# A change to a kernel

A Trainium2 kernel in raw Bass. Each change is traced through the code before it is run; then its result is given, and at the end why.

## The inputs

The reference program's inputs, by name, type and shape:

~~~text
L0_attn_a_hidden_states: float32 [2, 512, 256]
L0_attn_a_x_proj_w: float32 [48, 256]
L0_attn_a_dt_proj_w: float32 [256, 16]
L0_attn_a_dt_proj_b: float32 [256]
L0_attn_a_A_log: float32 [256, 16]
L0_attn_a_D: float32 [256]
L0_attn_b_gamma: float32 [256]
L0_attn_b_Wq: float32 [256, 2048]
L0_attn_b_Wkv: float32 [256, 256]
L0_attn_b_Wo: float32 [2048, 256]
L0_ffn_gate_w: float32 [16, 256]
L0_ffn_Wg: float32 [16, 256, 128]
L0_ffn_Wu: float32 [16, 256, 128]
L0_ffn_Wd: float32 [16, 128, 256]
L0_ffn_sWg: float32 [256, 256]
L0_ffn_sWu: float32 [256, 256]
L0_ffn_sWd: float32 [256, 256]
L1_attn_a_Wq: float32 [2048, 256]
L1_attn_a_Wk: float32 [512, 256]
L1_attn_a_Wv: float32 [512, 256]
L1_attn_a_Wo: float32 [256, 2048]
L1_attn_b_wq: float32 [256, 2048]
L1_attn_b_wk: float32 [256, 2048]
L1_attn_b_wv: float32 [256, 2048]
L1_attn_b_wo: float32 [2048, 256]
L1_ffn_gate_w: float32 [64, 256]
L1_ffn_w_gate: float32 [64, 256, 176]
L1_ffn_w_up: float32 [64, 256, 176]
L1_ffn_w_down: float32 [64, 176, 256]
L1_ffn_sw_gate: float32 [256, 352]
L1_ffn_sw_up: float32 [256, 352]
L1_ffn_sw_down: float32 [352, 256]
~~~

## The kernel

This version passes the check below. Parts that the changes do not touch are left out, as marked.

~~~python
from contextlib import ExitStack
import concourse.bass as bass
from concourse import mybir
F32 = mybir.dt.float32
BF16 = mybir.dt.bfloat16
F32R = mybir.dt.float32r
ALU = mybir.AluOpType
ACT = mybir.ActivationFunctionType
AX = mybir.AxisListType
P = 128
T, H = 1024, 256
SEQ = 512
NSEQ = T // SEQ
NT, NC = T // P, H // P
EPS = 1e-5
HEADS = 16
N_STATE, DT_RANK = 16, 16
# ... lines 18 to 21 left out
NE1, TOP1, FF1 = 64, 6, 176
CAP = 32
HF1 = FF1 // 2
GE = P // CAP
# ... lines 26 to 30 left out
        self.sem = nc.alloc_semaphore(f"{name}_{nc.next_id()}")
# ... lines 32 to 36 left out
def wait(eng, count, n, i=0, per=0):
    if isinstance(i, int):
        n += i * per
        if n > 0:
            eng.wait_ge(count.sem, n + count.prime)
    else:
        assert n + count.prime > 0, (count.sem, n)
        eng.wait_ge(count.sem, i * per + (n + count.prime))
# ... lines 45 to 49 left out
        self.g, self.turn, self.gamma, self.split = g, turn, gamma, split
        self.rounds = 2 if again else 1
        self.stats, self.moments, self.rooted, self.over, self.normed, self.turned = (
            Count(nc, n) for n in ("stats", "moments", "rooted", "over", "normed", "turned"))
# ... lines 54 to 62 left out
    def wait_xn(self, eng):
        eng.wait_ge(self.normed.sem, NT * self.rounds)
    def vector(self, dve):
        g, half = self.g, NT // 2
# ... lines 67 to 94 left out
        src, dst = self.turn[:, c, s * SEQ:(s + 1) * SEQ], self.g.xt[:, c, s * SEQ:(s + 1) * SEQ]
# ... lines 96 to 104 left out
        g, half = self.g, NT // 2
# ... lines 106 to 122 left out
        g, half = self.g, NT // 2
# ... lines 124 to 159 left out
        norm = Norm(nc, g, wide)
# ... lines 161 to 167 left out
            sp.dma_start(pick1[:, :], d["pick"]).then_inc(c["loaded"].sem, 16)
# ... lines 169 to 205 left out
            pe.sem_inc(c["summed"].sem, c["summed"].prime)
            pe.wait_ge(c["split"].sem, 1)
# ... lines 208 to 225 left out
                    last.then_inc(c["summed"].sem, 1)
# ... lines 227 to 241 left out
                last.then_inc(c["turned"].sem, 1)
# ... lines 243 to 298 left out
            dve.tensor_copy(stack[2 * HALF:A3, :], rest[2 * HALF:A3, :]).then_inc(c["split"].sem, 1)
# ... lines 300 to 336 left out
                dve.wait_ge(c["turned"].sem, t + 2)
# ... lines 338 to 340 left out
def mixture(nc, g, d):
# ... lines 342 to 369 left out
    ):
        norm = Norm(nc, g, outs[:, :, :].rearrange("p (c a) h -> p c (a h)", c=NC), split=True)
# ... lines 372 to 383 left out
            pe.sem_inc(c["down"].sem, c["down"].prime)
            pe.sem_inc(c["inner"].sem, c["inner"].prime)
# ... lines 386 to 408 left out
                    last.then_inc(c["inner"].sem, 1)
# ... lines 410 to 422 left out
                        last.then_inc(c["down"].sem, 1)
# ... lines 424 to 490 left out
        def _(dve):
# ... lines 492 to 500 left out
            def inner_low(i, n, s):
                wait(dve, c["high"], 2 * n + s + 1, i, 4)
                cut = slice(s * SEQ, (s + 1) * SEQ)
                dve.tensor_tensor(inner_lo[:, n % 2, cut], inner[:, s, :], inner_hi[:, n % 2, cut].bitcast(F32),
                                  ALU.subtract).then_inc(c["low"].sem, 1)
            def add(i, n, half):
                for t in range(4 * half, 4 * half + 4):
                    if t % 4 == 0:
                        wait(dve, c["down"], 2 * n + t // 4 + 1, i, 4)
# ... lines 510 to 516 left out
            own = [0]
            def link(op):
                own[0] += 1
                op.then_inc(c["own"].sem, 1)
                dve.wait_ge(c["own"].sem, own[0])
# ... lines 522 to 555 left out
def attention(nc, g, d, name, kv_every, window, gamma=None, again=False):
    UNITS = HEADS * NSEQ
    U = 4 if kv_every == 4 else 2
    BODY = U * NSEQ
    LOOPS = HEADS // U - 1
    KVSLOTS = 2 if kv_every == 1 else 1
    NQ = SEQ // P
    groups = [[0, 1], [2, 3]] if window else [[0, 1], [2], [3]]
    NG = len(groups)
    keys = [list(range(max(0, t - 1) if window else 0, t + 1)) for t in range(NQ)]
    cols, psum_col, width = [], [], []
    for gr in groups:
        at = 0
# ... lines 569 to 576 left out
    def before(m, kind):
        if m < 0 and kv_every < HEADS:
            return before(m + BODY, kind) - before(BODY, kind)
        if m < 0:
            return m + NSEQ if kind == "rope" else NSEQ
        kv = sum(has_kv(j) for j in range(m))
        return kv if kind == "v" else m + kv
    per_rope = BODY if kv_every == HEADS else before(BODY, "rope")
    per_v = 0 if kv_every == HEADS else before(BODY, "v")
    c = {n: Count(nc, n, p) for n, p in (
# ... lines 587 to 594 stand in the diff
    with ExitStack() as ctx:
        def sb(name, shape, dtype):
            return ctx.enter_context(sbuf(nc, name, shape, dtype))
        wo = sb("wo", [P, 2, H], F32)
# ... lines 599 to 604 left out
        wk_hi = sb("wk_hi", [P, KVSLOTS, NC, P], F32R)
        wk_lo = sb("wk_lo", [P, KVSLOTS, NC, P], F32R)
# ... lines 607 to 617 stand in the diff
        sums = sb("sums", [P, NSEQ, NQ], F32)
        recip = sb("recip", [P, NSEQ, NQ], F32)
        o = sb("o", [P, HEADS, T], F32)
        banks = ctx.enter_context(psum(nc, "banks", [P, 8, SEQ], F32))
        block = ctx.enter_context(nc.Block())
        norm = Norm(nc, g, banks[:, 0:4, :].rearrange("p (c s) n -> p c (s n)", c=NC), gamma=gamma, again=again,
                    split=True)
# ... lines 625 to 635 stand in the diff
            return c["pt_" + mover[gi]], n * len(own) + own.index(gi) + 1, BODY * len(own)
        @block.sync
        def _(sp):
# ... lines 639 to 641 left out
            def load(i, h):
                at = bass.ds(i * U + h, 1) if not isinstance(i, int) else slice(i * U + h, i * U + h + 1)
# ... lines 644 to 646 left out
                wait(sp, c["wo_low"], h - 1, i, U)
                sp.dma_start(wo[:, h % 2:h % 2 + 1, :], d[name + "_o"][:, at, :]).then_inc(wo_full[h % 2].sem, 16)
                if has_kv(NSEQ * h) and kv_every < HEADS:
                    kvh = h // kv_every
                    at = bass.ds(i * (U // kv_every) + kvh, 1)
                    wait(sp, c["vproj"], NSEQ * (kvh + 1 - KVSLOTS), i, per_v)
# ... lines 653 to 662 left out
        def _(pe):
# ... lines 664 to 666 left out
            norm.wait_parts(pe)
            pe.wait_ge(c["ready"].sem, 1)
            def rope_unit(i, m, which):
                s = m % NSEQ
                r = before(m, "rope") + which
                wait(pe, c["cosed"], r - 1, i, per_rope)
                if which == 0:
                    h = m // NSEQ
                    wait(pe, c["wq_low"], h + 1, i, U)
                    hi, lo = wq_hi[:, h % 2], wq_lo[:, h % 2]
                else:
                    kvh = m // NSEQ // kv_every
                    wait(pe, c["wk_low"], kvh + 1, i, U // kv_every)
                    hi, lo = wk_hi[:, kvh % KVSLOTS], wk_lo[:, kvh % KVSLOTS]
                cut = slice(s * SEQ, (s + 1) * SEQ)
# ... lines 682 to 685 left out
                last.then_inc(c["proj"].sem, 1)
            def value_unit(i, m):
# ... lines 688 to 690 left out
                wait(pe, c["vkept"], before(m, "v"), i, per_v)
                if not VBANK:
                    wait(pe, c["okept"], m - 1, i, BODY)
                for t in range(NQ):
                    for kc in range(NC):
                        last = pe.matmul(v_bank[:, t * P:(t + 1) * P],
                                         g.xt[:, kc, s * SEQ + t * P:s * SEQ + (t + 1) * P],
                                         wkv[:, kvh % KVSLOTS, 1, kc, :], start=(kc == 0), stop=(kc == NC - 1))
                last.then_inc(c["vproj"].sem, 1)
            def score(i, m, gi):
# ... lines 701 to 719 stand in the diff
                at = 0
                for t in groups[gi]:
                    for x in range(len(keys[t])):
                        last = pe.transpose(t_bank[(NG * n + gi) % 2][:, at:at + P],
                                            prob[:, s, cols[t] + x * P:cols[t] + (x + 1) * P], g.ident[:, :])
                        at += P
                last.then_inc(c["turned"].sem, 1)
            def sum_values(i, n):
                s = n % NSEQ
                for e in ("v", "a"):
                    own = [j for j in range(NG) if mover[j] == e]
                    wait(pe, c["pt_" + e], (n + 1) * len(own), i, BODY * len(own))
                wait(pe, c["okept"], n, i, BODY)
                wait(pe, c["vkept"], before(n + 1, "v"), i, per_v)
                if not VBANK:
                    m = min(n + 2, UNITS - i * BODY) if isinstance(i, int) else n + 2
                    wait(pe, c["vkept"], before(m, "v"), i, per_v)
# ... lines 737 to 742 left out
            def slot(i, n):
                static = isinstance(i, int)
                live = lambda m: not static or 0 <= i * BODY + m < UNITS
                kv = lambda m: has_kv(m) and (kv_every < HEADS or static and i * BODY + m < NSEQ)
# ... lines 747 to 766 left out
            for u in range(2 * NT):
                t, half = u // 2, u % 2
                wait(pe, c["wo_low"], HEADS)
                wait(pe, c["o_low"], u + 1)
                to = banks[:, t // 2, (t % 2) * H:(t % 2 + 1) * H]
                for h in range(WO):
                    o_hi, o_lo = (part[:, half, h, :] for part in o_stage)
                    hi, lo = (w[:, half * WO + h, :] for w in (wo_hi, wo_lo))
# ... lines 775 to 782 left out
        def move_turned(eng, i, n, gi):
            s = n % NSEQ
            wait(eng, c["turned"], NG * n + gi + 1, i, NG * BODY)
            wait(eng, c["values"], n - 1, i, BODY)
            at = 0
            for t in groups[gi]:
                m = len(keys[t])
                src = t_bank[(NG * n + gi) % 2][:, at:at + m * P].rearrange("p (k q) -> p k q", q=P)
                dst = pt[:, s, keys[t][0]:keys[t][-1] + 1, t * P:(t + 1) * P]
                if mover[gi] == "v":
                    last = eng.tensor_copy(dst, src)
                else:
                    last = eng.activation(dst, src, ACT.Copy)
                at += m * P
# ... lines 797 to 803 stand in the diff
                wait(act, wq_full[h % 2], 16 * (h // 2) + 16, i, 16 * U // 2)
                wait(act, c["proj"], before(m - 3, "rope") + 1, i, per_rope)
                act.activation(wq_hi[:, h % 2], wq[:, h % 2], ACT.Copy).then_inc(c["wq_high"].sem, 1)
# ... lines 807 to 809 left out
                if has_kv(m) and (kv_every < HEADS or m == 0):
                    kvh = h // kv_every
                    wait(act, kv_full[kvh % KVSLOTS], 16 * (kvh // KVSLOTS) + 16, i, 16 * (U // kv_every) // KVSLOTS)
                    wait(act, c["proj"], before((kvh - KVSLOTS) * kv_every * NSEQ + 1, "rope") + 2, i, per_rope)
                    act.activation(wk_hi[:, kvh % KVSLOTS], wkv[:, kvh % KVSLOTS, 0], ACT.Copy) \
                        .then_inc(c["wk_high"].sem, 1)
            def swap_halves(i, m, which):
                r = before(m, "rope") + which
                wait(act, c["proj"], r + 1, i, per_rope)
                wait(act, c["rotated"], r - 1, i, per_rope)
# ... lines 820 to 825 stand in the diff
                wait(act, c["turned"], NG * (m - 2) + gi + 1, i, NG * BODY)
                for t in groups[gi]:
                    n = len(keys[t]) * P
                    last = act.activation(prob[:, s, cols[t]:cols[t] + n], s_bank[gi][:, psum_col[t]:psum_col[t] + n],
                                          ACT.Exp, bias=peak[:, s, t:t + 1], accum_out=sums[:, s, t:t + 1])
                last.then_inc(c["expd"].sem, 1)
            def slot(i, n):
                static = isinstance(i, int)
                live = lambda m: not static or 0 <= i * BODY + m < UNITS
                kv = lambda m: has_kv(m) and (kv_every < HEADS or static and i * BODY + m < NSEQ)
                if n % NSEQ == 0 and live(n + 4):
                    weights_high(i, n + 4)
                for gi in range(NG):
                    if gi == NG - 1 and live(n):
# ... lines 840 to 845 stand in the diff
                        swap_halves(i, n + 3, 1)
                if live(n):
# ... lines 848 to 850 left out
                    at = bass.ds(i * U + h, 1) if not static else slice(i * U + h, i * U + h + 1)
                    act.activation(o[:, at, s * SEQ:(s + 1) * SEQ].rearrange("p a n -> p (a n)"), o_bank,
                                   ACT.Copy).then_inc(c["okept"].sem, 1)
                if live(n + 2) and kv(n + 2):
                    m = n + 2
                    wait(act, c["vproj"], before(m, "v") + 1, i, per_v)
                    wait(act, c["values"], m - 1, i, BODY)
                    act.activation(v[:, m % NSEQ].rearrange("p t n -> p (t n)"), v_bank, ACT.Copy) \
                        .then_inc(c["vkept"].sem, 1)
            def o_high(u):
                wait(act, c["proj"], before(BODY, "rope") + LOOPS * per_rope)
                wait(act, c["okept"], UNITS - 1 if u < NT else UNITS)
                wait(act, c["o_used"], u - 1)
                act.activation(o_stage[0][:, u % 2], o_half(u), ACT.Copy).then_inc(c["o_high"].sem, 1)
# ... lines 865 to 879 left out
        def _(dve):
            norm.vector(dve)
# ... lines 882 to 888 stand in the diff
                wait(dve, c["scores"], NG * m + gi + 1, i, NG * BODY)
                wait(dve, c["expd"], NG * (m - 2) + gi + 1, i, NG * BODY)
                for t in groups[gi]:
                    last = dve.reduce_max(peak[:, s, t:t + 1],
                                          s_bank[gi][:, psum_col[t]:psum_col[t] + len(keys[t]) * P],
                                          axis=AX.X, negate=True)
                last.then_inc(c["peak"].sem, 1)
            def recips(i, m, gi):
                s = m % NSEQ
# ... lines 898 to 907 stand in the diff
                    .then_inc(c["sined"].sem, 1)
            def slot(i, n):
                static = isinstance(i, int)
                live = lambda m: not static or 0 <= i * BODY + m < UNITS
                kv = lambda m: has_kv(m) and (kv_every < HEADS or static and i * BODY + m < NSEQ)
                for gi in range(NG):
# ... lines 914 to 916 left out
                            recips(i, n + 1, gi - 1)
                    if live(n) and mover[gi] == "v":
# ... lines 919 to 924 stand in the diff
                        rotate(i, n + 3, 1)
                if n % NSEQ == 0 and live(n + 4):
                    out_low(i, n + 4)
            def out_low(i, m):
                h = m // NSEQ
                wait(dve, c["wo_high"], h + 1, i, U)
                dve.tensor_tensor(wo_lo[:, head_at(i, h), :], wo[:, h % 2:h % 2 + 1, :],
                                  wo_hi[:, head_at(i, h), :].bitcast(F32), ALU.subtract).then_inc(c["wo_low"].sem, 1)
# ... lines 933 to 947 left out
            def add_out(pair):
                dve.wait_ge(c["o_used"].sem, 4 * (pair + 1))
# ... lines 950 to 957 left out
        def _(pool):
            for n in ("rotated", "wq_low", "wk_low"):
                pool.sem_inc(c[n].sem, c[n].prime)
            def weights_low(i, m):
                h = m // NSEQ
                wait(pool, c["wq_high"], h + 1, i, U)
                pool.tensor_tensor(wq_lo[:, h % 2], wq[:, h % 2], wq_hi[:, h % 2].bitcast(F32), ALU.subtract) \
                    .then_inc(c["wq_low"].sem, 1)
                if has_kv(m) and (kv_every < HEADS or m == 0):
                    kvh = h // kv_every
                    k = kvh % KVSLOTS
                    wait(pool, c["wk_high"], kvh + 1, i, U // kv_every)
                    pool.tensor_tensor(wk_lo[:, k], wkv[:, k, 0], wk_hi[:, k].bitcast(F32), ALU.subtract) \
                        .then_inc(c["wk_low"].sem, 1)
            def norms(i, m, gi):
                s = m % NSEQ
                wait(pool, c["recip"], NG * m + gi + 1, i, NG * BODY)
                pool.sem_inc(c["turns"].sem, 1)
                for t in groups[gi]:
                    part = prob[:, s, cols[t]:cols[t] + len(keys[t]) * P]
# ... lines 978 to 989 stand in the diff
                live = lambda m: not static or 0 <= i * BODY + m < UNITS
                kv = lambda m: has_kv(m) and (kv_every < HEADS or static and i * BODY + m < NSEQ)
# ... lines 992 to 998 stand in the diff
                    if kv(n + 3):
                        rotated(i, n + 3, 1)
# ... lines 1001 to 1008 left out
    finish(nc, [*c.values(), *norm.counts])
def capacity_mixture(nc, g, d):
    c = {n: Count(nc, n, p) for n, p in (
        ("loaded", 0), ("own_v", 0), ("logits", 0), ("shared_w", 0), ("peak", 0), ("expd", 0), ("masked", 0),
# ... lines 1013 to 1019 stand in the diff
    SENTINEL = 2.0
    BODY = 2
    LOOPS = NG1 // BODY - 1
    with ExitStack() as ctx:
        def sb(name, shape, dtype):
            return ctx.enter_context(sbuf(nc, name, shape, dtype))
# ... lines 1026 to 1028 left out
        slot1 = sb("slot1", [P, CAP], F32)
        own = sb("own", [P, GE * 3], F32)
        peak = sb("peak", [P, NT], F32)
# ... lines 1032 to 1035 left out
        maskb = sb("maskb", [P, NT, NE1], BF16)
        prior = sb("prior", [P, NT, NE1], BF16)
        place = sb("place", [P, NT, NE1], F32)
# ... lines 1039 to 1046 stand in the diff
        shinner = sb("shinner", [P, 2, SEQ], F32)
        shin_hi = sb("shin_hi", [P, NSH, T], F32R)
        shin_lo = sb("shin_lo", [P, NSH, T], F32R)
# ... lines 1050 to 1057 stand in the diff
        acted = sb("acted", [P, FF1], F32)
        actt = sb("actt", [HF1, 2, P], F32)
        y = sb("y", [P, H], F32)
        yparts = sb("yparts", [P, 2, 2, H], F32R)
# ... lines 1062 to 1069 stand in the diff
        b_sh = acc[:, :, :].rearrange("p (b s) h -> p b (s h)", s=2)
        @block.sync
        def _(sp):
            for to, name in ((router[:, :, :], "router1"), (ranks1[:, :], "before"), (slot1[:, :], "slot1"),
# ... lines 1074 to 1077 left out
            with sp.Fori(0, NG1 // BODY) as i:
                for k in range(BODY):
                    at = bass.ds(BODY * i + k, 1)
                    wait(sp, c["inner"], k - 1, i, BODY)
                    sp.dma_start(wgu[:, k], d["w1_gu"][at].rearrange("o p e c n -> p (o e) c n")) \
                        .then_inc(gu_full[k].sem, 16)
                    wait(sp, c["down"], k - 1, i, BODY)
                    sp.dma_start(wd[:, k], d["w1_d"][at].rearrange("o p e c n -> p (o e) c n")) \
                        .then_inc(d_full[k].sem, 16)
        def live(i, m):
# ... lines 1088 to 1094 stand in the diff
            pe.wait_ge(c["loaded"].sem, 64)
            for t in range(NT):
                for kc in range(NC):
                    last = pe.matmul(banks[:, 0, t * NE1:(t + 1) * NE1], g.xt[:, kc, t * P:(t + 1) * P],
# ... lines 1099 to 1107 left out
            norm.wait_parts(pe)
            pe.wait_ge(c["sw_low"].sem, 1)
            for j in range(NSH):
                for s in range(NSEQ):
# ... lines 1112 to 1115 left out
                    cut, col = slice(s * SEQ, (s + 1) * SEQ), slice(j * P, (j + 1) * P)
                    for which in range(2):
                        to = b_sh[:, (n % 2) * 2 + which, :]
                        for kc in range(NC):
                            hi, lo = shgu_hi[:, which, kc, col], shgu_lo[:, which, kc, col]
# ... lines 1121 to 1126 left out
            for t in range(NT):
                if t % (NT // NSEQ) == 0:
                    wait(pe, c["slow"], (NSH - 1) * NSEQ + t // (NT // NSEQ) + 1)
                cut = slice(t * P, (t + 1) * P)
                for j in range(NSH):
                    pe.matmul(acc[:, t, :], shin_hi[:, j, cut], shd_hi[:, j, :],
                              start=(j == 0 and t % 2 == 0), stop=True, skip_group_check=True)
                    pe.matmul(acc[:, t, :], shin_hi[:, j, cut], shd_lo[:, j, :], start=False, stop=True,
                              skip_group_check=True)
# ... lines 1136 to 1157 stand in the diff
                for j in range(4):
                    t = 4 * half + j
                    last = pe.matmul(b_spread[:, j * P:(j + 1) * P], pick[:, k, t, :], g.identb[:, :],
                                     start=True, stop=True)
                last.then_inc(c[f"spread{half}"].sem, 1)
# ... lines 1163 to 1173 stand in the diff
            def turn(i, n):
                wait(pe, c["acted"], n + 1, i, BODY)
                wait(pe, c["split"], n, i, BODY)
                for j in range(2):
                    last = pe.transpose(b_turn[:, j * P:(j + 1) * P], acted[:, j * HF1:(j + 1) * HF1], g.ident[:, :])
                last.then_inc(c["turned"].sem, 1)
            def down(i, n):
# ... lines 1181 to 1188 left out
                last.then_inc(c["down"].sem, 1)
            def sum_up(i, n):
                k = n % 2
                wait(pe, c["split"], n + 1, i, BODY)
                wait(pe, c["kept0"], n + 1, i, BODY)
                wait(pe, c["kept1"], n + 1, i, BODY)
                for t in range(NT):
                    for part in range(2):
                        last = pe.matmul(acc[:, t, :], pickt[:, k, t * P:(t + 1) * P], yparts[:, k, part, :],
# ... lines 1198 to 1207 stand in the diff
                    spread(i, n + 1, 0)
# ... lines 1209 to 1214 stand in the diff
            slot(0, -1)
            slot(0, 0)
            slot(0, 1)
# ... lines 1218 to 1223 left out
        def _(act):
# ... lines 1225 to 1227 left out
            act.wait_ge(c["peak"].sem, 1)
# ... lines 1229 to 1231 left out
            last.then_inc(c["expd"].sem, 1)
            for n in range(NSH * NSEQ + 1):
                if n < NSH * NSEQ:
# ... lines 1235 to 1260 stand in the diff
                        .then_inc(c["moved"].sem, 1)
                if live(i, n + 1):
                    m = n + 1
                    wait(act, c["spread1"], m + 1, i, BODY)
                    wait(act, c["summed"], m - 1, i, BODY)
                    act.activation(pickt[:, m % 2, SEQ:T], b_spread, ACT.Copy).then_inc(c["kept1"].sem, 1)
# ... lines 1267 to 1275 left out
        def _(pool):
            pool.wait_ge(c["shared_w"].sem, 32)
            for n, (w, hi, lo) in enumerate(((shgu, shgu_hi, shgu_lo), (shd, shd_hi, shd_lo))):
                w, hi, lo = (a[tuple([slice(None)] * len(a.shape))] for a in (w, hi, lo))
                pool.tensor_copy(hi, w).then_inc(c["sw_high"].sem, 1)
                pool.wait_ge(c["sw_high"].sem, n + 1)
                pool.tensor_tensor(lo, w, hi.bitcast(F32), ALU.subtract).then_inc(c["sw_low"].sem, 1)
            for n in range(NSH * NSEQ):
                pool.wait_ge(c["shigh"].sem, n + 1)
                j, s = n // NSEQ, n % NSEQ
                cut = slice(s * SEQ, (s + 1) * SEQ)
                pool.tensor_tensor(shin_lo[:, j, cut], shinner[:, n % 2, :], shin_hi[:, j, cut].bitcast(F32),
# ... lines 1288 to 1294 stand in the diff
                done[0] += 1
                op.then_inc(c["own_v"].sem, 1)
                dve.wait_ge(c["own_v"].sem, done[0])
            norm.vector(dve)
            norm.wait_xn(dve)
# ... lines 1300 to 1304 left out
            dve.reduce_max(peak[:, :], banks[:, 0, :].rearrange("p (t e) -> p t e", t=NT), axis=AX.X, negate=True) \
                .then_inc(c["peak"].sem, 1)
            dve.wait_ge(c["expd"].sem, 1)
# ... lines 1308 to 1324 left out
            op.then_inc(c["masked"].sem, 1)
            def shared_product(n):
                dve.wait_ge(c["ssilu"].sem, n + 1)
# ... lines 1328 to 1341 stand in the diff
            shared_product(2)
            link(dve.tensor_copy(wpart[:, :, :], wrest[:, :, :]))
# ... lines 1344 to 1348 left out
            link(dve.tensor_scalar(place[:, :, :].rearrange("p t e -> p (t e)"), banks[:, 1, :], 1.0, 2.0 * CAP,
                                   ALU.add, ALU.min))
# ... lines 1351 to 1357 stand in the diff
                at = bass.ds((BODY * i + m) * GE, GE) if not isinstance(i, int) \
                    else slice((BODY * i + m) * GE, (BODY * i + m + 1) * GE)
                dve.tensor_tensor(pick[:, m % 2].rearrange("p t (e s) -> p t e s", s=CAP),
# ... lines 1361 to 1376 stand in the diff
                    dve.tensor_tensor(acted[:, :], silu[:, :], b_inner[:, FF1:2 * FF1], ALU.mult) \
                        .then_inc(c["acted"].sem, 1)
                if live(i, n + 1):
                    m = n + 1
# ... lines 1381 to 1386 stand in the diff
                    k = n % 2
                    wait(dve, c["down"], n + 1, i, BODY)
                    wait(dve, c["sloted"], n + 1, i, BODY)
                    wait(dve, c["summed"], n - 1, i, BODY)
                    dve.tensor_scalar(y[:, :], b_out, wslot[:, k:k + 1], None, ALU.mult).then_inc(c["chain"].sem, 1)
                    dve.tensor_scalar(yparts[:, k, 0, :], b_out, wslot[:, k:k + 1], None, ALU.mult) \
                        .then_inc(c["chain"].sem, 1)
# ... lines 1394 to 1399 stand in the diff
            slot(0, 1)
            with dve.Fori(1, LOOPS) as i:
# ... lines 1402 to 1405 left out
            wait(dve, c["summed"], NG1)
# ... lines 1407 to 1416 left out
        nc.sbuf_tensor("xn", [P, NT, H], F32) as g.xn,
# ... lines 1418 to 1463 left out
def kernel(**inputs):
# ... lines 1465 to 1488 left out
    arrays["pick"] = np.tile(np.eye(2 * N_STATE, dtype=np.float32), (3, 1))
    gate, up, down = (a["L0_ffn_" + n] for n in ("Wg", "Wu", "Wd"))
# ... lines 1491 to 1493 left out
    down = np.concatenate([down, sdown.reshape(2, FF0, H)])
# ... lines 1495 to 1499 left out
    rope = np.stack([np.concatenate([cos, cos]), np.concatenate([-sin, sin])], 1)
# ... lines 1501 to 1504 left out
    pairs = np.concatenate([np.arange(0, P, 2), np.arange(1, P, 2)])
    def unpaired(w):
        return w.T.reshape(H, -1, P)[:, :, pairs].reshape(H, -1)
    kv = a["L0_attn_b_Wkv"]
# ... lines 1509 to 1526 left out
    arrays["slot1"] = np.tile(np.arange(1, CAP + 1, dtype=np.float32), (P, 1))
# ... lines 1528 to 1540 left out
~~~

## The check

Each version is built for the chip and then run in the instruction-level simulator with its race detector on. The run must end, and the outputs must be finite and agree with the reference within bounds. A version can fail by a data race, a semaphore race, a deadlock, NaN or inf, wrong values, a read of memory that it has not written, or a refusal by the build. The simulator fills memory that was never written with NaN and refuses most reads of bytes that still belong to an earlier tile.

## Change 1, to the kernel above

~~~diff
--- before.py
+++ after.py
@@ -587,8 +587,8 @@
         ("loaded", 0), ("wo_even", 0), ("wo_odd", 0), ("wo_high", 0), ("wo_low", 2), ("o_high", 0), ("o_low", 0),
         ("o_used", 0), ("wq_even", 0), ("wq_odd", 0), ("kv_even", 0), ("kv_odd", 0), ("ready", 0), ("turns", 0),
         ("wq_high", 2), ("wq_low", 2), ("wk_high", 2), ("wk_low", 2),
-        ("proj", 8), ("swapped", 4), ("cosed", 6), ("sined", 4), ("rotated", 6),
-        ("vproj", 4), ("vkept", 4), ("scores", 8), ("peak", 0), ("expd", 8), ("recip", 0), ("normed", 0),
+        ("proj", 8), ("swapped", 4), ("cosed", 6), ("sined", 4), ("rotated", 6), ("part_high", 6), ("part_low", 6),
+        ("vproj", 4), ("vkept", 4), ("scores", 8), ("peak", 0), ("expd", 8), ("recip", 0), ("normed", 0), ("normed_v", 0),
         ("turned", 8), ("pt_v", 8), ("pt_a", 8), ("values", 6), ("okept", 4))}
     wq_full, kv_full = (c["wq_even"], c["wq_odd"]), (c["kv_even"], c["kv_odd"])
     VBANK = window
@@ -607,11 +607,9 @@
         ropes = sb("ropes", [P, 2, 2, SEQ], F32)
         mask1 = sb("mask1", [P, 2, P], F32)
         mask = sb("mask", [P, 2, P], BF16)
-        q = sb("q", [P, NSEQ, SEQ], F32)
-        k = sb("k", [P, NSEQ, SEQ], F32)
+        q_parts = [sb("q_" + n, [P, NSEQ, SEQ], F32R) for n in ("hi", "lo")]
+        k_parts = [sb("k_" + n, [P, NSEQ, SEQ], F32R) for n in ("hi", "lo")]
         v = sb("v", [P, NSEQ, NQ, P], F32)
-        swap = sb("swap", [P, 2, SEQ], F32)
-        cosed = sb("cosed", [P, 2, SEQ], F32)
         prob = sb("prob", [P, NSEQ, WIDTH], F32)
         pt = sb("pt", [P, NSEQ, NQ, SEQ], F32)
         peak = sb("peak", [P, NSEQ, NQ], F32)
@@ -625,11 +623,13 @@
         wo_full = (c["wo_even"], c["wo_odd"])
         WO = HEADS // 2
         o_stage = [part[:, :, :].rearrange("p k (h n) -> p k h n", n=P) for part in (g.xh, g.xl)]
+        swap, cosed = (g.xn[:, 4 * a:4 * a + 4, :].rearrange("p (b t) h -> p b (t h)", b=2) for a in range(2))
         s_bank = [banks[:, j, :] for j in range(NG)]
         t_bank = [banks[:, 3 + j, :] for j in range(2)]
         p_bank = [banks[:, 5 + j, :] for j in range(2)]
         o_bank = banks[:, 7, :]
         v_bank = banks[:, 2, :] if VBANK else o_bank
+        NPOOL = 2
         mover = ["v", "a"] if window else ["v", "v", "a"]
         def turned_by(n, gi):
             own = [j for j in range(NG) if mover[j] == mover[gi]]
@@ -701,19 +701,27 @@
                 s = m % NSEQ
                 if gi == 0:
                     r = before(m + 1, "rope") if m >= 0 else 0
-                    wait(pe, c["rotated"], r, i, per_rope)
+                    wait(pe, c["part_low"], r, i, per_rope)
                 wait(pe, c["expd"], NG * (m - 1) + gi + 1, i, NG * BODY)
                 for t in groups[gi]:
                     out = s_bank[gi][:, psum_col[t]:psum_col[t] + len(keys[t]) * P]
-                    pe.matmul(out, q[:, s, t * P:(t + 1) * P],
-                              k[:, s, keys[t][0] * P:(keys[t][-1] + 1) * P], start=True, stop=False)
+                    n = max(len(keys[t]), 2) * P
+                    wide = s_bank[gi][:, psum_col[t]:psum_col[t] + n]
+                    q_hi, q_lo = (part[:, s, t * P:(t + 1) * P] for part in q_parts)
+                    k_hi, k_lo = (part[:, s, keys[t][0] * P:keys[t][0] * P + n] for part in k_parts)
+                    pe.matmul(wide, q_hi, k_hi, start=True, stop=False)
+                    pe.matmul(wide, q_hi, k_lo, start=False, stop=False)
+                    pe.matmul(wide, q_lo, k_hi, start=False, stop=False)
                     lo = 0 if window and len(keys[t]) == 2 else 1
                     last = pe.matmul(out[:, (len(keys[t]) - 2 + lo) * P:], g.identb[:, :],
                                      mask[:, lo:, :].rearrange("p a n -> p (a n)"), start=False, stop=True)
                 last.then_inc(c["scores"].sem, 1)
             def turn(i, n, gi):
                 s = n % NSEQ
-                wait(pe, c["normed"], NG * n + gi + 1, i, NG * BODY)
+                if gi < NPOOL:
+                    wait(pe, c["normed"], NPOOL * n + gi + 1, i, NPOOL * BODY)
+                else:
+                    wait(pe, c["normed_v"], n + 1, i, BODY)
                 j = NG * n + gi - 2
                 cnt, at, per = turned_by(j // NG, j % NG)
                 wait(pe, cnt, at, i, per)
@@ -797,7 +805,7 @@
             last.then_inc(c["pt_" + mover[gi]].sem, 1)
         @block.scalar
         def _(act):
-            for n in ("swapped", "expd", "pt_a", "okept", "vkept", "wq_high", "wk_high"):
+            for n in ("swapped", "part_high", "expd", "pt_a", "okept", "vkept", "wq_high", "wk_high"):
                 act.sem_inc(c[n].sem, c[n].prime)
             def weights_high(i, m):
                 h = m // NSEQ
@@ -820,6 +828,12 @@
                 act.activation(swap[0:P // 2, r % 2, :], p_bank[r % 2][P // 2:P, :], ACT.Copy)
                 act.activation(swap[P // 2:P, r % 2, :], p_bank[r % 2][0:P // 2, :], ACT.Copy) \
                     .then_inc(c["swapped"].sem, 1)
+            def rope_high(i, m, which):
+                r = before(m, "rope") + which
+                wait(act, c["rotated"], r + 1, i, per_rope)
+                wait(act, c["scores"], NG * (m - 1), i, NG * BODY)
+                act.activation((k_parts if which else q_parts)[0][:, m % NSEQ, :], cosed[:, r % 2, :], ACT.Copy) \
+                    .then_inc(c["part_high"].sem, 1)
             def exps(i, m, gi):
                 s = m % NSEQ
                 wait(act, c["peak"], NG * m + gi + 1, i, NG * BODY)
@@ -840,6 +854,10 @@
                         move_turned(act, i, n, NG - 1)
                     if live(n + 1):
                         exps(i, n + 1, gi)
+                if live(n + 2):
+                    rope_high(i, n + 2, 0)
+                    if kv(n + 2):
+                        rope_high(i, n + 2, 1)
                 if live(n + 3):
                     swap_halves(i, n + 3, 0)
                     if kv(n + 3):
@@ -882,7 +900,7 @@
             dve.wait_ge(c["loaded"].sem, 48)
             dve.tensor_scalar(mask[:, :, :], mask1[:, :, :], NEG, None, ALU.mult) \
                 .then_inc(c["ready"].sem, 1)
-            for n in ("cosed", "sined", "pt_v", "wo_low"):
+            for n in ("cosed", "sined", "part_low", "pt_v", "wo_low"):
                 dve.sem_inc(c[n].sem, c[n].prime)
             def peaks(i, m, gi):
                 s = m % NSEQ
@@ -898,10 +916,17 @@
                 wait(dve, c["expd"], NG * m + gi + 1, i, NG * BODY)
                 cut = slice(groups[gi][0], groups[gi][-1] + 1)
                 dve.reciprocal(recip[:, s, cut], sums[:, s, cut]).then_inc(c["recip"].sem, 1)
+            def rope_low(i, m, which):
+                s = m % NSEQ
+                r = before(m, "rope") + which
+                hi, lo = k_parts if which else q_parts
+                wait(dve, c["part_high"], r + 1, i, per_rope)
+                dve.tensor_tensor(lo[:, s, :], cosed[:, r % 2, :], hi[:, s, :].bitcast(F32), ALU.subtract) \
+                    .then_inc(c["part_low"].sem, 1)
             def rotate(i, m, which):
                 r = before(m, "rope") + which
                 wait(dve, c["swapped"], r + 1, i, per_rope)
-                wait(dve, c["rotated"], r - 1, i, per_rope)
+                wait(dve, c["part_low"], r - 1, i, per_rope)
                 dve.tensor_tensor(cosed[:, r % 2, :], p_bank[r % 2], ropes[:, which, 0, :], ALU.mult) \
                     .then_inc(c["cosed"].sem, 1)
                 dve.tensor_tensor(swap[:, r % 2, :], swap[:, r % 2, :], ropes[:, which, 1, :], ALU.mult) \
@@ -919,6 +944,17 @@
                         move_turned(dve, i, n, gi)
                 if live(n + 1):
                     recips(i, n + 1, NG - 1)
+                    if NG > NPOOL:
+                        m, s = n + 1, (n + 1) % NSEQ
+                        wait(dve, c["recip"], NG * (m + 1), i, NG * BODY)
+                        for t in groups[-1]:
+                            row = prob[:, s, cols[t]:cols[t] + len(keys[t]) * P]
+                            dve.tensor_scalar(row, row, recip[:, s, t:t + 1], None, ALU.mult) \
+                                .then_inc(c["normed_v"].sem, 1)
+                if live(n + 2):
+                    rope_low(i, n + 2, 0)
+                    if kv(n + 2):
+                        rope_low(i, n + 2, 1)
                 if live(n + 3):
                     rotate(i, n + 3, 0)
                     if kv(n + 3):
@@ -978,12 +1014,10 @@
                     last = pool.tensor_scalar(part, part, recip[:, s, t:t + 1], None, ALU.mult)
                 last.then_inc(c["normed"].sem, 1)
             def rotated(i, m, which):
-                s = m % NSEQ
                 r = before(m, "rope") + which
                 wait(pool, c["sined"], r + 1, i, per_rope)
                 wait(pool, c["cosed"], r + 1, i, per_rope)
-                wait(pool, c["scores"], NG * (m - 1), i, NG * BODY)
-                pool.tensor_tensor((k if which else q)[:, s, :], cosed[:, r % 2, :], swap[:, r % 2, :], ALU.add) \
+                pool.tensor_tensor(cosed[:, r % 2, :], cosed[:, r % 2, :], swap[:, r % 2, :], ALU.add) \
                     .then_inc(c["rotated"].sem, 1)
             def slot(i, n):
                 static = isinstance(i, int)
@@ -992,7 +1026,7 @@
                 if n % NSEQ == 0 and live(n + 4):
                     weights_low(i, n + 4)
                 if live(n + 1):
-                    for gi in range(NG):
+                    for gi in range(NPOOL):
                         norms(i, n + 1, gi)
                 if live(n + 3):
                     rotated(i, n + 3, 0)
@@ -1013,7 +1047,7 @@
         ("places", 0), ("sparts", 0), ("routed", 0), ("sinner", 0), ("ssilu", 0), ("sprod", 0), ("shigh", 0), ("slow", 0),
         ("sw_high", 0), ("sw_low", 0), ("xpart", 0), ("xrest", 0),
         ("gu_even", 0), ("gu_odd", 0), ("d_even", 0), ("d_odd", 0),
-        ("picked", 4), ("gathered", 4), ("buffered", 4), ("sloted", 4), ("spread0", 4), ("spread1", 4),
+        ("picked", 4), ("paired", 4), ("gathered", 4), ("weighed", 4), ("buffered", 4), ("sloted", 4), ("spread0", 4), ("spread1", 4),
         ("kept0", 4), ("kept1", 4), ("inner", 4), ("silu", 4), ("acted", 4), ("turned", 4), ("moved", 4),
         ("down", 4), ("split", 4), ("summed", 4), ("chain", 0), ("parted", 0))}
     gu_full, d_full = (c["gu_even"], c["gu_odd"]), (c["d_even"], c["d_odd"])
@@ -1039,8 +1073,8 @@
         wrest = sb("wrest", [P, NT, NE1], F32)
         wpart = sb("wpart", [P, NT, NE1], BF16)
         wparts = sb("wparts", [P, NT, NE1, 3], BF16)
-        xrest = sb("xrest", [P, NT, H], F32)
-        xparts = sb("xparts", [P, 3, NT, H], BF16)
+        x_hi = sb("x_hi", [P, NT, H], F32R)
+        x_lo = sb("x_lo", [P, NT, H], F32R)
         shgu, shgu_hi, shgu_lo = (sb("shgu", [P, 2, NC, NSH * P], dt) for dt in (F32, F32R, F32R))
         shd, shd_hi, shd_lo = (sb("shd", [P, NSH, H], dt) for dt in (F32, F32R, F32R))
         shsilu = sb("shsilu", [P, 2, SEQ], F32)
@@ -1050,8 +1084,9 @@
         wgu = sb("wgu", [P, 2, GE, NC, 2 * FF1], F32)
         wd = sb("wd", [HF1, 2, GE, 2, H], F32)
         pick = sb("pick", [P, 2, NT, P], BF16)
+        pair = sb("pair", [P, NT, 2 * P], F32R)
         pickt = sb("pickt", [P, 2, T], F32R)
-        buf = sb("buf", [P, 2, NC, P], F32)
+        buf = sb("buf", [P, NC, 2 * P], F32)
         wtmp = sb("wtmp", [P, 2, GE * 3], F32)
         wslot = sb("wslot", [P, 2], F32)
         silu = sb("silu", [P, FF1], F32)
@@ -1062,8 +1097,8 @@
         acc = ctx.enter_context(psum(nc, "acc", [P, NT, H], F32))
         banks = ctx.enter_context(psum(nc, "banks", [P, 4, SEQ], F32))
         block = ctx.enter_context(nc.Block())
-        b_gather, b_weight = banks[:, 0, 0:NC * P], banks[:, 0, NC * P:NC * P + GE * 3]
-        b_spread, b_inner = banks[:, 1, :], banks[:, 2, 0:2 * FF1]
+        b_gather, b_spread = banks[:, 0, :], banks[:, 1, :]
+        b_inner, b_weight = banks[:, 2, 0:2 * FF1], banks[:, 2, 2 * FF1:2 * FF1 + GE * 3]
         b_turn, b_out = banks[0:HF1, 3, 0:2 * P], banks[:, 3, H:2 * H]
         norm = Norm(nc, g, banks[:, :, :].rearrange("p (c s) n -> p c (s n)", c=NC), split=True)
         wparts_g = wparts[:, :, :, :].rearrange("p t (n e) c -> p t n (e c)", e=GE)
@@ -1088,7 +1123,7 @@
             return not isinstance(i, int) or 0 <= i * BODY + m < NG1
         @block.tensor
         def _(pe):
-            for n in ("inner", "down", "gathered", "spread0", "spread1", "turned", "summed"):
+            for n in ("inner", "down", "gathered", "weighed", "spread0", "spread1", "turned", "summed"):
                 pe.sem_inc(c[n].sem, c[n].prime)
             norm.tensor(pe)
             norm.wait_xt(pe)
@@ -1136,22 +1171,25 @@
                     pe.matmul(acc[:, t, :], shin_lo[:, j, cut], shd_hi[:, j, :], start=False, stop=True,
                               skip_group_check=True)
             pe.wait_ge(c["parted"].sem, 1)
-            def gather(i, m):
+            def gather(i, q):
+                wait(pe, c["paired"], q + 1, i, 1)
+                wait(pe, c["buffered"], q, i, 1)
+                for hc in range(NC):
+                    for t in range(NT):
+                        for part in (x_hi, x_lo):
+                            last = pe.matmul(b_gather[:, hc * 2 * P:(hc + 1) * 2 * P], part[:, t, hc * P:(hc + 1) * P],
+                                             pair[:, t, :], start=(t == 0 and part is x_hi),
+                                             stop=(t == NT - 1 and part is x_lo))
+                last.then_inc(c["gathered"].sem, 1)
+            def weigh(i, m):
                 k = m % 2
                 wait(pe, c["picked"], m + 1, i, BODY)
-                wait(pe, c["buffered"], m, i, BODY)
                 wait(pe, c["sloted"], m, i, BODY)
-                for hc in range(NC):
-                    for t in range(NT):
-                        for part in range(3):
-                            pe.matmul(b_gather[:, hc * P:(hc + 1) * P], xparts[:, part, t, hc * P:(hc + 1) * P],
-                                      pick[:, k, t, :], start=(t == 0 and part == 0),
-                                      stop=(t == NT - 1 and part == 2))
                 at = bass.ds(BODY * i + m, 1) if not isinstance(i, int) else slice(BODY * i + m, BODY * i + m + 1)
                 for t in range(NT):
                     last = pe.matmul(b_weight, pick[:, k, t, :], wparts_g[:, t, at, :].rearrange("p o w -> p (o w)"),
                                      start=(t == 0), stop=(t == NT - 1))
-                last.then_inc(c["gathered"].sem, 1)
+                last.then_inc(c["weighed"].sem, 1)
             def spread(i, m, half):
                 k = m % 2
                 wait(pe, c["kept1" if half == 0 else "kept0"], m + half, i, BODY)
@@ -1163,11 +1201,12 @@
             def inner(i, n):
                 k = n % 2
                 wait(pe, gu_full[k], 16 * (n // 2) + 16, i, 16)
-                wait(pe, c["buffered"], n + 1, i, BODY)
+                wait(pe, c["buffered"], n // 2 + 1, i, 1)
                 wait(pe, c["acted"], n, i, BODY)
+                wait(pe, c["sloted"], n + 1, i, BODY)
                 for kc in range(NC):
                     for e in range(GE):
-                        last = pe.matmul(b_inner[e * CAP:(e + 1) * CAP, :], buf[:, k, kc, e * CAP:(e + 1) * CAP],
+                        last = pe.matmul(b_inner[e * CAP:(e + 1) * CAP, :], buf[:, kc, k * P + e * CAP:k * P + (e + 1) * CAP],
                                          wgu[:, k, e, kc, :], start=(kc == 0), stop=(kc == NC - 1),
                                          tile_position=(0, e * CAP))
                 last.then_inc(c["inner"].sem, 1)
@@ -1198,10 +1237,10 @@
                                          start=False, stop=True, skip_group_check=True)
                 last.then_inc(c["summed"].sem, 1)
             def slot(i, n):
-                if live(i, n + 1):
-                    gather(i, n + 1)
                 if live(i, n):
                     inner(i, n)
+                if n % 2 == 1 and live(i, n + 1):
+                    gather(i, (n + 1) // 2)
                 if live(i, n - 1):
                     sum_up(i, n - 1)
                 if live(i, n + 1):
@@ -1209,6 +1248,7 @@
                 if live(i, n):
                     turn(i, n)
                 if live(i, n + 1):
+                    weigh(i, n + 1)
                     spread(i, n + 1, 1)
                 if live(i, n):
                     down(i, n)
@@ -1235,26 +1275,26 @@
                     act.wait_ge(c["sinner"].sem, n + 1)
                     wait(act, c["sprod"], n - 1)
                     act.activation(shsilu[:, n % 2, :], b_sh[:, (n % 2) * 2, :], ACT.Silu).then_inc(c["ssilu"].sem, 1)
-                if n < 3:
-                    wait(act, c["xrest"], n)
-                    src = xrest if n else g.xn
-                    act.activation(xparts[:, n], src[:, :, :], ACT.Copy).then_inc(c["xpart"].sem, 1)
+                if n == 0:
+                    norm.wait_xn(act)
+                    act.activation(x_hi[:, :, :], g.xn[:, :, :], ACT.Copy).then_inc(c["xpart"].sem, 1)
                 if n:
                     j, s = (n - 1) // NSEQ, (n - 1) % NSEQ
                     act.wait_ge(c["sprod"].sem, n)
                     act.activation(shin_hi[:, j, s * SEQ:(s + 1) * SEQ], shinner[:, (n - 1) % 2, :], ACT.Copy) \
                         .then_inc(c["shigh"].sem, 1)
             def slot(i, n):
-                if live(i, n + 1):
-                    m = n + 1
-                    wait(act, c["gathered"], m + 1, i, BODY)
-                    wait(act, c["inner"], m - 1, i, BODY)
-                    act.activation(buf[:, m % 2].rearrange("p c s -> p (c s)"), b_gather, ACT.Copy) \
-                        .then_inc(c["buffered"].sem, 1)
                 if live(i, n):
                     wait(act, c["inner"], n + 1, i, BODY)
                     wait(act, c["acted"], n, i, BODY)
                     act.activation(silu[:, :], b_inner[:, 0:FF1], ACT.Silu).then_inc(c["silu"].sem, 1)
+                if n % 2 == 1 and live(i, n + 1):
+                    q = (n + 1) // 2
+                    wait(act, c["gathered"], q + 1, i, 1)
+                    wait(act, c["inner"], n + 1, i, BODY)
+                    act.activation(buf[:, :, :].rearrange("p c s -> p (c s)"), b_gather, ACT.Copy) \
+                        .then_inc(c["buffered"].sem, 1)
+                if live(i, n):
                     wait(act, c["turned"], n + 1, i, BODY)
                     wait(act, c["down"], n, i, BODY)
                     act.activation(actt[:, :, :].rearrange("p c s -> p (c s)"), b_turn, ACT.Copy) \
@@ -1288,7 +1328,7 @@
                                    ALU.subtract).then_inc(c["slow"].sem, 1)
         @block.vector
         def _(dve):
-            for n in ("picked", "sloted", "kept0", "acted", "split"):
+            for n in ("picked", "paired", "sloted", "kept0", "acted", "split"):
                 dve.sem_inc(c[n].sem, c[n].prime)
             done = [0]
             def link(op):
@@ -1328,14 +1368,11 @@
                 wait(dve, c["slow"], n - 1)
                 dve.tensor_tensor(shinner[:, n % 2, :], shsilu[:, n % 2, :],
                                   b_sh[:, (n % 2) * 2 + 1, :], ALU.mult).then_inc(c["sprod"].sem, 1)
-            def rest(part):
-                src = xrest if part else g.xn
-                dve.wait_ge(c["xpart"].sem, part + 1)
-                dve.tensor_tensor(xrest[:, :, :], src[:, :, :], xparts[:, part], ALU.subtract).then_inc(c["xrest"].sem, 1)
             shared_product(0)
-            rest(0)
             shared_product(1)
-            rest(1)
+            dve.wait_ge(c["xpart"].sem, 1)
+            dve.tensor_tensor(x_lo[:, :, :], g.xn[:, :, :], x_hi[:, :, :].bitcast(F32), ALU.subtract) \
+                .then_inc(c["xrest"].sem, 1)
             link(dve.tensor_copy(wpart[:, :, :], wrest[:, :, :]))
             dve.tensor_copy(wparts[:, :, :, 0], wpart[:, :, :])
             link(dve.tensor_tensor(wrest[:, :, :], wrest[:, :, :], wpart[:, :, :], ALU.subtract))
@@ -1351,7 +1388,7 @@
             link(dve.tensor_tensor(place[:, :, :], place[:, :, :], maskb[:, :, :], ALU.mult))
             shared_product(4)
             shared_product(5)
-            dve.wait_ge(c["xpart"].sem, 3)
+            dve.wait_ge(c["xrest"].sem, 1)
             dve.sem_inc(c["parted"].sem, 1)
             def picks(i, m):
                 wait(dve, c["spread1"], m - 1, i, BODY)
@@ -1361,16 +1398,18 @@
                                   place[:, :, at].unsqueeze(3).broadcast_to([P, NT, GE, CAP]),
                                   slot1[:, :].unsqueeze(1).unsqueeze(1).broadcast_to([P, NT, GE, CAP]),
                                   ALU.is_equal).then_inc(c["picked"].sem, 1)
-            chained = [0]
+            def pairs(i, q):
+                wait(dve, c["gathered"], q, i, 1)
+                at = bass.ds((2 * i + 2 * q) * GE, 2 * GE) if not isinstance(i, int) \
+                    else slice((2 * i + 2 * q) * GE, (2 * i + 2 * q + 2) * GE)
+                for half in range(2):
+                    cut = slice(half * NT // 2, (half + 1) * NT // 2)
+                    last = dve.tensor_tensor(pair[:, cut, :].rearrange("p t (e s) -> p t e s", s=CAP),
+                                             place[:, cut, at].unsqueeze(3).broadcast_to([P, NT // 2, 2 * GE, CAP]),
+                                             slot1[:, :].unsqueeze(1).unsqueeze(1)
+                                             .broadcast_to([P, NT // 2, 2 * GE, CAP]), ALU.is_equal)
+                last.then_inc(c["paired"].sem, 1)
             def slot(i, n):
-                if live(i, n + 1):
-                    m = n + 1
-                    wait(dve, c["gathered"], m + 1, i, BODY)
-                    wait(dve, c["buffered"], m + 1, i, BODY)
-                    wait(dve, c["split"], m - 1, i, BODY)
-                    dve.tensor_tensor_reduce(out=wtmp[:, m % 2, :], in0=b_weight, in1=own[:, :], scale=1.0, scalar=0.0,
-                                             op0=ALU.mult, op1=ALU.add, accum_out=wslot[:, m % 2:m % 2 + 1]) \
-                        .then_inc(c["sloted"].sem, 1)
                 if live(i, n):
                     wait(dve, c["silu"], n + 1, i, BODY)
                     wait(dve, c["turned"], n, i, BODY)
@@ -1381,6 +1420,11 @@
                     wait(dve, c["spread0"], m + 1, i, BODY)
                     wait(dve, c["summed"], m - 1, i, BODY)
                     dve.tensor_copy(pickt[:, m % 2, 0:SEQ], b_spread).then_inc(c["kept0"].sem, 1)
+                    wait(dve, c["weighed"], m + 1, i, BODY)
+                    wait(dve, c["split"], m - 1, i, BODY)
+                    dve.tensor_tensor_reduce(out=wtmp[:, m % 2, :], in0=b_weight, in1=own[:, :], scale=1.0, scalar=0.0,
+                                             op0=ALU.mult, op1=ALU.add, accum_out=wslot[:, m % 2:m % 2 + 1]) \
+                        .then_inc(c["sloted"].sem, 1)
                 if live(i, n + 2):
                     picks(i, n + 2)
                 if live(i, n):
@@ -1394,6 +1438,9 @@
                     wait(dve, c["chain"], 2 * n + 2, i, 2 * BODY)
                     dve.tensor_tensor(yparts[:, k, 1, :], y[:, :], yparts[:, k, 0, :].bitcast(F32), ALU.subtract) \
                         .then_inc(c["split"].sem, 1)
+                if n % 2 == 0 and live(i, n + 2):
+                    pairs(i, (n + 2) // 2)
+            pairs(0, 0)
             picks(0, 0)
             slot(0, -1)
             slot(0, 0)
~~~

### Trace

1. Inventory, in diff order.
 - Attention counts: `part_high` and `part_low` (prime 6), `normed_v` (prime 0).
 - Buffers: `q`, `k`, `swap`, `cosed` go. F32R `q_parts` and `k_parts` come. `swap` and `cosed` become views of `g.xn`. `NPOOL = 2`.
 - PE `score`: three F32R products, widened to two key blocks, waiting on `part_low`. `turn`: `normed` or `normed_v`.
 - ACT `rope_high`, DVE `rope_low`, a DVE normalisation of the last group, Pool `rotated` in place, Pool `norms` for two groups only.
 - Capacity mixture: counts `paired` and `weighed`; `x_hi`, `x_lo`, `pair`; one `buf` for two units; `b_weight` moved from bank 0 to bank 2; `gather` once per two units; new `weigh` and `pairs`; slots reordered on PE, ACT and DVE; `rest` and `chained` removed.

2. Attention views and space. `g.xn` is [P, 8, 256], so `[:, 4a:4a+4]` regrouped with b=2 is [P, 2, 512], the old shape. Space: 8192 B for old q and k plus 8192 B for old swap and cosed against 16384 B for four new parts, no growth. Does a write to `swap` meet a norm reader of xn? The first write follows `wait(act, c["proj"], r + 1, ...)`; that projection follows `norm.wait_parts(pe)` and the norm's PE work in the same stream. DVE's `cosed` write waits for `swapped`. The norm body is left out, so an unseen later reader of xn cannot be judged here.

3. Who frees each rope slot? `rotate` writes `cosed[r % 2]` after `wait(dve, c["part_low"], r - 1, ...)`, so part r-2 has been subtracted, which itself followed `part_high`. `swap_halves` waits `rotated` r-1, so Pool has read that swap slot. Pool writes cosed in place after both `sined` and `cosed`. `rope_high` waits `rotated` r+1; `rope_low` waits `part_high` r+1. All four chains close. The primes are incremented in the ACT list (`part_high`) and the DVE list (`part_low`).

4. Overwriting q_parts for unit m: the old tenant is m-2. `wait(act, c["scores"], NG * (m - 1), ...)` demands every score of units 0..m-2; for m=2, NG=3 that is 3, all of unit 0. The low write follows the high one. For K the slot is m%2 also, so the same count serves.

5. Do ACT, DVE, PE and Pool circle? ACT slot n does `exps(n+1)`, then `rope_high(n+2)`, then `swap_halves(n+3)`. Pool made `rotated(n+2)` in slot n-1. DVE does `recips(n+1)`, `rope_low(n+2)`, `rotate(n+3)`. The position of `peaks` is left out (lines 914 to 916). Peaks of n+1 is the only unit needed by `exps(n+1)` in slot n, and its scores need `part_low(n+1)`, issued in DVE slot n-1. `rotate(n+3, 0)` needs parts through r-2, all issued just above. No circle is visible in printed lines. `turns` now gets two increments per unit instead of three where NG is 3; no printed line waits on it.

6. Register trips with `kv_every == HEADS`: `before(2)` is 2+2=4, and i adds BODY. The body uses m=n+2 at least 2 in the new calls, so the early K entries are included. Static K calls occur only for m 0 and 1 through `kv`.

7. Widened score. For t=0 n is 256 and K columns 0..255 exist, since `k_parts` holds all 512. Output is `psum_col[0]` plus 256, running over columns belonging to t=1. Does it spoil t=1? PE writes t=0 before t=1 in the `for t` loop, and t=1 opens with `start=True`, which overwrites. The Trainium skill's PSUM page says a clear removes bits, not data, so t=0's finished 128 columns stay. The column table is left out; with `at = 0` and ascending t, it fits the bank. For t=0, `lo=1`, mask lands at column 0.

8. Last-group normalisation: only NG=3, `groups[-1]` is [3], so one increment per unit, matching `wait(pe, c["normed_v"], n + 1, i, BODY)`. DVE waits on its own `recip` before reading it, and `recips` waited for `expd`. Pool emits two `normed` per unit, matching `NPOOL * n + gi + 1`. `prob` is rewritten only after `turned`, so both readers are done.

9. Capacity pairing. `gather(i, q)` runs at odd n: slot(0,-1) gives q=0, slot(0,1) gives q=1, trip i=3 gives index 4, and the last trip i=7, n=1 asks `live` of unit 16, which is false. `pairs(i, 1)` at n=0 covers experts (2i+2)*4 for eight, units 2i+2 and 2i+3. `pairs(0, 0)` gives the first. Waits: pairs needs `gathered` i+q, gather needs `paired` i+q+1 and `buffered` i+q. At i=3, q=1: 4, 5, 4. All agree.

10. `buf`: gather column hc*256 + slot; ACT copies 512 columns; `inner` reads `buf[:, kc, k * P + e * CAP:...]`, the same layout. ACT overwrites it after `wait(act, c["inner"], n + 1, i, BODY)`, so both old units are used. `inner` waits `buffered` i+1 for n 0 and 1. The copy is issued in ACT's odd slot before `turned`, and gather precedes turn on PE, so no loop arises.

11. Bank 2 now holds `b_inner` 0..351 and `b_weight` 352..363, 1456 B of 2048. Could `weigh(n+1)` write while ACT or DVE reads `b_inner`? PE runs `turn(i, n)` first, which waits `acted` n+1; DVE's product followed `silu`, so both readers are finished. Could `inner(n)` write while DVE reads `b_weight`? New `wait(pe, c["sloted"], n + 1, ...)` holds it. Clearing bits between complete groups harms nothing.

12. DVE slot -1: `spread0(0)` then `kept0`, then `weighed(0)`, `sloted(0)`, `picks(1)`. PE slot -1: gather, spread half 0, weigh, spread half 1 after `kept0`. It proceeds. `picks(m)` waits `spread1` m-1; weigh of m-2 precedes that spread on PE, and the tensor engine page says matmuls complete in program order, so `pick` is free. `wslot` reuse waits `split`.

13. Parts: `x_hi` follows `norm.wait_xn(act)`, `x_lo` follows `xpart`, and `parted` follows `xrest`; PE waits `parted`. ACT and DVE make F32R outputs, as `inner_lo` does with its bitcast. `chained` has no printed user. `pair` has 4-D operands with three free dimensions.

14. Space here: minus 20480 B, plus 24576 B; `buf` remains 2048 B. Growth is 4096 B. Some allocations are left out, so the total cannot be formed. PSUM is unchanged.

15. Weighing. No fault follows from printed lines. The riskiest new access is `b_weight` beside `b_inner` in bank 2, closed by the `acted` wait in `turn` and the `sloted` wait in `inner`. What remains open is hidden: a wait on `turns`, a late reader of xn, and the space total. The forecast is a pass.

Verdict before the run: it passes the check (chance of passing: 77 in 100).

### Result

The version failed with a data race.

~~~text
RaceCondition: Single-core race (core 0)
READ(pick_8322) without proper synchronization with prior op WRITE(pick_8322) which is DVE instruction #1853, but this READ is only synchronized with DVE instructions through #1852.
Prior Instruction I-9543 : DVE TensorTensor out=[dt.bfloat16@pick_8322_set:[[2048, 128], [1, 1024]]] in=[dt.float32@place_8304_set:[[512, 128], [64, 8], [1, 4], [0, 32]], dt.float32@slot1_8295_set:[[32, 128], [0, 8], [0, 4], [1, 32]]] op=AluOpType.is_equal  update:S[picked_8272]++1
Current Instruction I-8659 :  PE Matmult out=[dt.float32@banks_8334_set+512:[[2048, 128], [1, 128]]] in=[dt.bfloat16@identb_set:[[128, 128], [1, 128]], dt.bfloat16@pick_8322_set:[[2048, 128], [1, 128]]] start_tensor_calc=True stop_tensor_calc=True tile_size=(128, 128) tile_position=(0, 0) 
~~~

## Trying a fix

The current instruction is a PE matmul writing `banks` at +512, bank 1, which is `b_spread`; it reads `pick` without waiting for DVE #1853, the `is_equal` that increments `picked`. PE is synchronized through #1852. DVE issues `pairs(0, 0)`, two operations of which the second increments `paired`, then `picks(0, 0)`: these fit #1851, #1852 and #1853. In PE `slot(0, -1)`, `gather` now waits for `paired` only, and `spread(i, n + 1, 0)` follows with no `picked` wait. The old `gather` waited for `picked` before both spreads. The change moved that wait into `weigh`, which comes after spread half 0. The repair must order half 0 after `picks(m)`. Moving `weigh` earlier would put its bank 2 write ahead of the `acted` wait in `turn`, so the wait belongs in `spread`. The other printed readers, `weigh` and half 1, come after a `picked` wait.

~~~diff
--- before.py
+++ after.py
@@ -1193,4 +1193,5 @@
             def spread(i, m, half):
                 k = m % 2
+                wait(pe, c["picked"], m + 1, i, BODY)
                 wait(pe, c["kept1" if half == 0 else "kept0"], m + half, i, BODY)
                 for j in range(4):
~~~

Spread of unit m now waits for m + 1 increments of `picked`, the count `weigh` uses. DVE issues `picks(n + 1)` in slot n - 1, or before the slots for unit 0, and it needs only `spread1` of unit n - 1, so no circle arises. No buffer or count is added. The bank 2 sharing, `pair` and `buf` recount clean, and the build already succeeded. The remaining risk is a later fault in the loop that this early race hid. Chance of passing: 88 in 100.

The patched version passed the check.

The pass confirms that half 0 needed a `picked` wait; the patched version was not run on a chip. `spread1` of unit n - 1 is not all that `picks(n + 1)` needs: it also stands behind the earlier waits of DVE slot n - 1, such as those for `spread0` and `weighed` of unit n. PE issues that work in its own slot n - 1, so no circle arises all the same. The patch cures the fault and gives up no part of the change. The same wait in `spread` half 1 and in `weigh` is redundant, since PE has already passed it in half 0, so neither adds order. A wait in `slot`, just ahead of `spread(i, n + 1, 0)`, would serve as well.

## Why change 1 failed

A wait on one DVE increment orders PE only after DVE work up to that increment, as the code's waits and the message show. Before the change, the `picked` wait at the head of `gather(i, m)` protected both units at risk, 0 and 1. From unit 2 on, the `split` wait in `sum_up` covers the write. A chip has the same hazard: the Trainium skill's architecture page says engines synchronise only through semaphores.

The trace in hindsight. Step 12 fell short. It traced "`spread0(0)` then `kept0`, then `weighed(0)`, `sloted(0)`, `picks(1)`" and concluded "It proceeds", which answers only deadlock. For `pick` it asked whether the buffer is free to overwrite, never whether it is written before `spread` reads it. Step 9 checked `paired`, which guards `pair`, and no step checked `picked` for `pick`.

The diff showed it: the `picked` wait stays as a context line but now sits under `def weigh(i, m)`, and `spread(i, n + 1, 0)`, which the kernel listing prints between two hunks of `slot`, stands above the added `weigh(i, n + 1)`. The first trip with numbers gives `wait(pe, c["kept1"], 0, 0, BODY)`, which emits no wait. Unit 1 was open too: in `slot(0, 0)`, `inner` waits for `sloted`, which DVE increments just before it issues `picks(0, 1)`.

Step 15 is false where it says "No fault follows from printed lines". It ranked `b_weight` as the riskiest access. The waits it named for that access hold, but the first `spread` was riskier, and every line that the race rests on is printed.

To carry over. When a semaphore wait moves later in an engine's stream, as when the function that held it is split, list every access on that stream that relied on the wait, and run the first trips, where a count of zero or less makes `wait` emit nothing.
